# A change to a kernel

A Trainium2 kernel in raw Bass. Each change is traced through the code before it is run; then its result is given, and at the end why.

## The inputs

The reference program's inputs, by name, type and shape:

~~~text
L0_attn_x: float32 [4, 1024, 1024]
L0_attn_wq_w: float32 [1024, 1024]
L0_attn_wq_b: float32 [1024]
L0_attn_wk_w: float32 [1024, 256]
L0_attn_wk_b: float32 [256]
L0_attn_wv_w: float32 [1024, 256]
L0_attn_wv_b: float32 [256]
L0_attn_wo_w: float32 [1024, 1024]
L0_attn_wo_b: float32 [1024]
L0_ffn_router_w: float32 [4, 1024]
L0_ffn_A: float32 [4, 16, 1024]
L0_ffn_B: float32 [4, 1024, 16]
L0_c: float32 [4, 1024]
L0_wmod: float32 [1024, 6144]
~~~

## The kernel

This version passes the check below. Parts that the changes do not touch are left out, as marked.

~~~python
import math
from contextlib import ExitStack
from dataclasses import dataclass
from typing import Any
import concourse.bass as bass
from concourse import mybir
ALU = mybir.AluOpType
ACT = mybir.ActivationFunctionType
F32 = mybir.dt.float32
F32R = mybir.dt.float32r
BF16 = mybir.dt.bfloat16
AX_X = mybir.AxisListType.X
P = 128
EPS = 1e-5
GATE_FLOOR = 0.25
def is_int(i, value):
    return isinstance(i, int) and i == value
@dataclass
class Ahead:
    q_st: Any
    k_st: Any
    mx: Any
# ... lines 23 to 36 left out
AHEAD = 22
def put_rows(sp, q_st, slot, m_rows, landed):
    rows = q_st[96:98, slot, :, :].bitcast(F32).rearrange("h j (t b r) -> h b (j t) r", b=4, r=32)
    for b in range(4):
        sp.dma_start(rows[:, b, :, :], m_rows[32 * b:32 * b + 32, slot % 2, :]).then_inc(landed, 16)
# ... lines 42 to 67 left out
def adaln_block(nc, x, w_q, w_k, w_v, w_o, b_q, b_k, b_v, b_o, lora_in, lora_out, c_t, w_mod, ident_in, earlier_in, out):
    NTOK, D = x.shape
    NB = c_t.shape[2]
    S = NTOK // NB
    KT = D // P
    NKV = w_k.shape[1]
    HD = 32
    REP = D // NKV
    G = NKV // HD
    E = 4
    R = lora_out.shape[0] // E
    BLK = 512
    NBLK = NTOK // BLK
    KVT = NKV // P
    assert S == 2 * BLK and REP * HD == P and KT == 8 and NBLK == 8 and G == 8
    NIT = NB * G
    q_hi_d = nc.dram_tensor("q_hi_d", (NIT, P, S), F32, kind="Internal").ap()
    q_lo_d = nc.dram_tensor("q_lo_d", (NIT, P, S), F32, kind="Internal").ap()
    k_hi_d = nc.dram_tensor("k_hi_d", (NIT * HD, S), F32, kind="Internal").ap()
    k_lo_d = nc.dram_tensor("k_lo_d", (NIT * HD, S), F32, kind="Internal").ap()
    v_d = nc.dram_tensor("v_d", (NIT, P, S // P, HD), F32, kind="Internal").ap()
    att_d = nc.dram_tensor("att_d", (NIT, P, S), F32, kind="Internal").ap()
    mod_raw_d = nc.dram_tensor("mod_raw_d", (4, NB, D), F32, kind="Internal").ap()
    mod_gate_d = nc.dram_tensor("mod_gate_d", (4, NB, D), F32, kind="Internal").ap()
    with ExitStack() as whole:
        def keep(name, shape, dt):
            return whole.enter_context(nc.sbuf_tensor(name, shape, dt))
        def sem(name):
            return whole.enter_context(nc.semaphore(name))
# ... lines 97 to 108 left out
        s_ps = whole.enter_context(nc.psum_tensor("s_ps", [P, 2, S], F32))
# ... lines 110 to 121 left out
        back_ps = whole.enter_context(nc.psum_tensor("back_ps", [P, 4, 512], F32))
        def at(name, shape, dt, offset):
            return nc.alloc_sbuf_tensor_at(name, shape, dt, offset=offset)
        meet = Meet(at("a_f", [P, 2, KT, P], F32, q_at),
                    [at(f"a_hi{u}", [P, KT, P], F32R, q_at + (2 + 2 * u) * S * 4) for u in range(2)],
                    [at(f"a_lo{u}", [P, KT, P], F32R, q_at + (3 + 2 * u) * S * 4) for u in range(2)],
                    at("x_sb", [P, 4, D], F32, p_at),
                    at("bo", [P, D], F32, p_at + 4 * D * 4), at("ga", [P, NB, D], F32, p_at + 7 * D * 4),
                    at("mod_rows", [NB * KT, 2, P], F32, p_at + 22 * D * 4), at("down", [P, KT, P], F32, p_at + 5 * D * 4),
# ... lines 131 to 134 left out
                    [sem(f"up_in{u}") for u in range(2)], sem("up_step"), sem("a_hi_done"), sem("a_lo_done"),
# ... lines 136 to 140 left out
        with nc.Block() as block:
            @block.sync
            def _(sp):
                attention[0](sp)
                ending[0](sp)
            @block.gpsimd
            def _(pool):
                attention[1](pool)
                ending[1](pool)
            @block.scalar
            def _(act):
                attention[2](act)
                ending[2](act)
            @block.vector
            def _(dve):
                attention[3](dve)
                ending[3](dve)
            @block.tensor
            def _(pe):
                attention[4](pe)
                ending[4](pe)
def project(nc, x, w_q, w_k, w_v, b_q, b_k, b_v, c_t, w_mod, ident_in, ident,
            q_hi_d, q_lo_d, k_hi_d, k_lo_d, v_d, mod_raw_d, mod_gate_d, ahead, q_at, k_at, m_at):
    NTOK, D = x.shape
    NB = c_t.shape[2]
    KT = D // P
    NKV = w_k.shape[1]
    KVT = NKV // P
    HD = 32
    G = NKV // HD
    NW = D + 2 * NKV
    BLK = 512
    HALF = 256
    HT = HALF // P
    QG, KG, VG = KT, KVT, BLK // P
    NG = QG + KG + VG
    QK = QG + KG
    SLOTS = 4
    MOD_CHUNKS = 2 * KT
    W_CHUNKS = 2 * KT
    OBANKS = 4
    NBLK = NTOK // BLK
    PREPARE = {-1: [("fetch", 0)], 0: [("stats", 0)], 1: [("norm", 0)], 2: [("turn", 0, 0), ("turn", 0, 1)],
# ... lines 184 to 187 left out
    MODULATE = {-1: [("rows", 0)], 3: [("mod", 0), ("rows", 1)], 11: [("mod", 1)]}
    PREPARE_FIRST = {-1: [("fetch", 0)], 3: [("stats", 0)], 4: [("norm", 0)],
# ... lines 190 to 195 left out
    MODULATE_FIRST = {6: [("rows", 0)], 8: [("mod", 0), ("rows", 1)], 11: [("mod", 1)]}
    BESIDE_LAST = {2 + n // 2: [("scores", n - n % 2), ("scores", n - n % 2 + 1)] for n in range(AHEAD)}
    BESIDE_LAST[-1] = [("pairs",)]
    BESIDE_LAST[10].append(("negate",))
    LATE = {1 + n // 2: [("w", KT + n - n % 2), ("w", KT + n - n % 2 + 1)] for n in range(KT)}
    FIRST = [("stats", 0), ("norm", 0), ("stats", 1), ("norm", 1), ("modulate", 0), ("shift", 0)]
# ... lines 202 to 210 left out
    RING = [("mod", 0, kt) for kt in range(KT)]
# ... lines 212 to 214 left out
    def slot_of(item):
        return RING.index(item) % SLOTS
    def loaded(item):
        at = RING.index(item)
        return sum(32 if e[0] == "w" and e[1] >= KT else 16 for e in RING[at % SLOTS:at + 1:SLOTS])
    def tile_at(i, hf, kt):
        return 2 * kt + hf if is_int(i, -1) else i * (2 * KT) + ((2 + hf) * KT + kt)
    def bank_at(i, hf, kt):
        return hf if is_int(i, -1) else kt % 2
    def events(prepare, modulate, first=False, last=False):
        seen = []
# ... lines 226 to 237 left out
    def blocks(eng, do):
        do(0, 0, 0, events(True, True, True), 0)
        with eng.Fori(0, NBLK // 2 - 1) as n:
            do(n * 2 + 1, n, 1, events(True, False), None)
            do(n * 2 + 2, n + 1, 0, events(True, True), n + 1)
        do(NBLK - 1, NB - 1, 1, events(False, False, last=True), None)
    with ExitStack() as ctx:
        def sb(name, shape, dt):
            return ctx.enter_context(nc.sbuf_tensor(name, shape, dt))
        def sem(name):
            return ctx.enter_context(nc.semaphore(name))
        def at(name, shape, dt, offset):
            return nc.alloc_sbuf_tensor_at(name, shape, dt, offset=offset)
# ... lines 251 to 277 left out
        o_ps = ctx.enter_context(nc.psum_tensor("o_ps", [P, OBANKS, 512], F32))
# ... lines 279 to 314 left out
        def normed(i, hf):
            return xn1 if is_int(i, -1) and hf == 1 else xn
        with nc.Block() as block:
            @block.sync
            def _(sp):
                def fetch(half):
                    sp.wait_ge(turned, half * KT)
                    sp.dma_start(xn[:, :, :], x[bass.ds(half * HALF, HALF), :].rearrange("(t p) d -> p t d", p=P))\
                      .then_inc(x_in, 16)
# ... lines 324 to 414 left out
            def _(act):
# ... lines 416 to 423 left out
                def weights(ch):
                    slot, kt = slot_of(("w", ch)), ch % KT
                    act.wait_ge(stage_in[slot], loaded(("w", ch)))
                    cols = slice(0, D) if ch < KT else slice(D, NW)
                    nc.scalar.copy(w_hi[:, kt, cols], stage[:, slot, 0:cols.stop - cols.start])\
                      .then_inc(w_hi_done, 1)
# ... lines 430 to 459 left out
                blocks(act, do)
            @block.gpsimd
            def _(pool):
                def weights(ch):
                    slot, kt = slot_of(("w", ch)), ch % KT
                    pool.wait_ge(w_hi_done, ch + 1)
                    nc.gpsimd.tensor_tensor(w_lo[:, kt, D:NW], stage[:, slot, 0:NW - D],
                                            w_hi[:, kt, D:NW].bitcast(F32),
                                            ALU.subtract).then_inc(wkv_lo_done, 1)
                def do(i, b, par, evs, vec):
                    for ev in evs:
                        if ev[0] == "turn":
# ... lines 472 to 474 left out
                            pool.wait_ge(h_hi_done, tile + 1)
                            nc.gpsimd.tensor_tensor(h_lo[1 - par][:, kt, cols], h_f[:, bank_at(i, hf, kt), :],
                                                    h_hi[1 - par][:, kt, cols].bitcast(F32), ALU.subtract)\
                              .then_inc(h_lo_done, 1)
                        elif ev[0] == "w" and ev[1] >= KT:
                            weights(ev[1])
                        elif ev[0] == "group" and ev[1] < QK:
                            g = ev[1]
                            pool.wait_ge(o_hi_done, i * QK + (g + 1))
                            nc.gpsimd.tensor_tensor(o_lo[:, g % 2, :], o_f[:, g % 2, :],
                                                    o_hi[:, g % 2, :].bitcast(F32), ALU.subtract)\
                              .then_inc(o_lo_done, 1)
# ... lines 487 to 489 left out
            def _(dve):
# ... lines 491 to 495 left out
                dve.wait_ge(c_step, 2)
                nc.vector.tensor_tensor(cr[:, :, :], cs[:, :, :], ce[:, :, :], ALU.mult).then_inc(c_step, 1)
                dve.wait_ge(c_step, 3)
                nc.vector.tensor_copy(c_rep[:, :, :].rearrange("p k (b r) -> p k b r", b=NB),
                                      cr[:, :, :].unsqueeze(3).broadcast_to([P, KT, NB, 8])).then_inc(c_done, 1)
                def do(i, b, par, evs, vec):
                    for ev in evs:
# ... lines 503 to 518 left out
                        elif ev[0] == "norm":
# ... lines 520 to 523 left out
                            for t in range(HT):
                                xs = normed(i, ev[1])[:, t, :]
                                last = nc.vector.tensor_scalar(xs, xs, mv[:, t, 0:1], rstd[:, t:t + 1],
                                                               ALU.subtract, ALU.mult)
                            last.then_inc(xn_ready, 1)
                        elif ev[0] == "shift":
# ... lines 530 to 547 left out
                        elif ev[0] == "turn":
# ... lines 549 to 555 left out
                            nc.vector.tensor_scalar(h_f[:, bank, :], t_ps[:, bank, 0:HALF],
                                                    scale1[:, kt, bass.ds(at, 1)], shift[:, kt, bass.ds(at, 1)],
                                                    ALU.mult, ALU.add).then_inc(h_ready, 1)
                        elif ev[0] == "group":
                            g = ev[1]
# ... lines 561 to 588 left out
                        elif ev == ("mod", 1):
# ... lines 590 to 596 left out
                            dve.wait_ge(row_step, vec * 3 + 2)
                            nc.vector.scalar_tensor_tensor(mmax[:, :], mrow[:, :], 0.0, mmax[:, :], ALU.is_ge, ALU.mult)
                            nc.vector.scalar_tensor_tensor(mmin[:, :], mrow[:, :], 0.0, mmin[:, :], ALU.is_lt, ALU.mult)\
                              .then_inc(row_step, 1)
                            dve.wait_ge(row_step, vec * 3 + 3)
# ... lines 602 to 607 left out
                def modulate(c, kt):
                    item = ("mod", c, kt)
                    slot = slot_of(item)
                    pe.wait_ge(stage_in[slot], loaded(item))
                    for j in range(4):
                        last = nc.tensor.matmul((m_ps, m1_ps)[c][32 * j:32 * j + 32, 0:HALF], c_rep[:, kt, :],
                                                stage[:, slot, j * HALF:(j + 1) * HALF],
                                                start=kt == 0, stop=kt == KT - 1)
                    last.then_inc(stage_used, 1)
                def first_groups(kt):
                    pe.wait_ge(h_lo_done, 2 * kt + 2)
                    pe.wait_ge(wq_lo_done, kt + 1)
                    for g in range(OBANKS):
                        for n, (h, w) in enumerate(((h_hi, w_hi), (h_hi, w_lo), (h_lo, w_hi))):
                            last = nc.tensor.matmul(o_ps[:, g, :], w[:, kt, g * P:(g + 1) * P], h[0][:, kt, :],
                                                    start=kt == 0 and n == 0, stop=kt == KT - 1 and n == 2)
                        if kt == KT - 1:
                            last.then_inc(o_ready, 1)
# ... lines 626 to 711 left out
def attend(nc, ctx, x, w_o, b_o, lora_in, lora_out, mod_raw_d, mod_gate_d, ident, wo_hi, wo_lo, wo_f,
           q_hi_d, q_lo_d, k_hi_d, k_lo_d, v_d, att_d, ahead, two_sum, back_ps, meet, p_at):
    NIT, _, S = q_hi_d.shape
    HD = 32
    REP = P // HD
    KT = w_o.shape[0] // P
    D = w_o.shape[1]
    SCALE = float(HD) ** -0.5
    QW = 512
    NQW = S // QW
    HEADS = REP // NQW
    NPAIR = NIT * REP // HEADS
    NKT = S // P
    STEPS = NKT
    TILES = STEPS * REP
    STACK = 3 * HD
    ROWS = STACK + 2
    QR = 4
    NS = HEADS * NKT
    SUMS = 6
    USED_AT = {0: 1, 1: 1, 2: 2, 3: 3, 4: 4, 5: 5}
    LATE = (6, 7)
    TWO = 2
    HALF = REP // 2
    TWO_STEPS = (4, 7)
    SUM_STEP = 7
    DIVIDE_STEPS = (7, 1, 2)
    MAX_STEP = 5
    NUM_FIRST = 352
    LORA_SCALE = 4.0
    FIRST_STEP = STEPS - 3
    FIRST = [4, 4, 4, 5, 5, 5, 5, 4, 4, 4, 4]
    assert sum(FIRST) == 3 * KT * NQW
    WO = 256
    PIECES = KT * D // WO
    SPLIT_PAR = 1
    EXTRA = 2
    HIGH_STEP = 1
    COPY_STEP = 2
    LOW_STEP = 3
    TILE_STEP = 5
    THIRD = {False: 4, True: 16}
    THIRD_LAST = 28
# ... lines 755 to 757 left out
    START_PLAN = [(1, e) for e in range(AHEAD - NS, NS)] + [(2, e) for e in range(NS // 2)]
    START_STEPS = [3, 3, 2, 2, 2, 2, 2, 2]
    assert sum(START_STEPS) == len(START_PLAN)
    STEADY_PLAN = [(1, e) for e in range(NS // 2, NS)] + [(2, e) for e in range(NS // 2)]
    def piece_at(pair, par, two):
        if is_int(pair, EXTRA):
            return PIECES - 1, 2
        if par != SPLIT_PAR or is_int(pair, NPAIR - 1):
            return None
        return two, (1 if is_int(pair, 1) else two + 2)
    def below(i, value):
        return isinstance(i, int) and i < value
    def bank_of(par, piece, k):
        begin = THIRD[piece is not None]
        if begin <= k < TILES - 1:
            bank, stood = (1, 3, 0)[k % 3], (k - 3 if k > begin else None)
        else:
            bank, stood = (0 if k == TILES - 1 else k % 2), k - 2
        return (bank ^ par if bank < 2 else bank), stood
    def beside(pair, slot, s):
        if is_int(pair, 0):
            at = sum(START_STEPS[:s])
            part = START_PLAN[at:at + START_STEPS[s]]
        else:
            part = STEADY_PLAN[2 * s:2 * s + 2]
        return [(pair + by, (slot + by) % QR, e) for by, e in part
                if not isinstance(pair, int) or pair + by < NPAIR]
    def sb(name, shape, dt):
        return ctx.enter_context(nc.sbuf_tensor(name, shape, dt))
    def sem(name):
        return ctx.enter_context(nc.semaphore(name))
# ... lines 789 to 813 left out
    exp_done = sem("exp_done")
    num_done = sem("num_done")
    sum_done = sem("sum_done")
    sum_used = sem("sum_used")
# ... lines 818 to 827 left out
    def pairs(eng, do):
        for pair in range(QR):
            do(pair, pair, pair // 2)
        with eng.Fori(1, NPAIR // QR - 1) as n:
            for slot in range(QR):
                do(n * QR + slot, slot, n * 2 + slot // 2)
        for pair in range(NPAIR - QR, NPAIR):
            do(pair, pair % QR, pair // 2)
    def pairs_by_two(eng, do):
        for pair in range(QR):
            do(pair, pair % 2, pair // 2)
        with eng.Fori(QR // 2, (NPAIR - QR) // 2) as n:
            for par in range(2):
                do(n * 2 + par, par, n)
        for pair in range(NPAIR - QR, NPAIR):
            do(pair, pair % 2, pair // 2)
    def columns(w, n):
        return w.rearrange("p k (h c) -> p (k h) c", c=WO)[:, bass.ds(n, 1), :].rearrange("p o c -> p (o c)")
    def sync(sp):
        def load_q(pair, slot):
            for row, src in ((0, q_hi_d), (1, q_lo_d), (2, q_hi_d)):
                sp.dma_start(q_st[row * HD:(row + 1) * HD, slot, :, :].bitcast(F32),
                             src.rearrange("i (j d) s -> (i j) d s", d=HD)[bass.ds(pair * HEADS, HEADS)]
                             .rearrange("j d s -> d j s")).then_inc(q_in[slot], 16)
        def load_k(it, u):
            for row, src in ((0, k_hi_d), (1, k_hi_d), (2, k_lo_d)):
                sp.dma_start(k_st[row * HD:(row + 1) * HD, u, :].bitcast(F32), src[bass.ds(it * HD, HD), :])\
                  .then_inc(k_in[u], 16)
        def load_v(it, u):
            sp.dma_start(v_sb[:, u, :, :], v_d.rearrange("i p t c -> (i p) t c")[bass.ds(it * P, P)])\
              .then_inc(v_in[u], 16)
        def put_max(pair, slot):
            sp.wait_ge(m_turned, pair + 1)
            put_rows(sp, q_st, slot, m_rows, m_in)
        def store(pair, par):
            sp.wait_ge(a_ready, pair + 1)
            for h in range(NQW):
                sp.dma_start(att_d.rearrange("i p s -> (i p) s")[bass.ds(pair * (HEADS * HD), HEADS * HD),
                                                                 h * QW:(h + 1) * QW],
                             a_sb[h * HEADS * HD:(h + 1) * HEADS * HD, par, :]).then_inc(a_out[par], 16)
        def load_a(T):
            src = att_d.rearrange("i p s -> (i p) s")[0:KT * P, T * P:(T + 1) * P]
            sp.dma_start(meet.a_f[:, T % 2, :, :], src.rearrange("(k p) s -> p k s", p=P)).then_inc(meet.a_in[T % 2], 16)
# ... lines 871 to 874 left out
        def do(pair, slot, it):
# ... lines 876 to 882 left out
            if slot % 2 == 1 and not is_int(it, NIT - 1):
                if not below(pair, 2):
                    sp.wait_ge(num_done, (pair - 1) * STEPS)
                load_v(it + 1, 1 - u)
            if is_int(pair, 0):
# ... lines 888 to 893 left out
            if is_int(pair, NPAIR - 2):
                sp.wait_ge(num_done, pair * STEPS)
                for v in range(2):
                    sp.dma_start(meet.mod_rows[:, v, :], mod_raw_d[1 + v].rearrange("b (k p) -> (b k) p", p=P))\
                      .then_inc(meet.mod_in, 16)
                sp.dma_start(meet.up_hi[:, 0, :].bitcast(F32), mod_gate_d[3, 0, :].partition_broadcast(P))\
                  .then_inc(meet.up_in[0], 16)
            if not (below(pair, 2) or is_int(pair, NPAIR - 1)):
                store(pair - 2, slot % 2)
            if not is_int(pair, NPAIR - 1):
                put_max(pair + 1, (slot + 1) % QR)
            else:
# ... lines 906 to 910 left out
                sp.wait_ge(sum_done, pair * SUMS + 1)
                sp.wait_ge(num_done, pair * STEPS + 2)
                for T in range(4):
                    sp.dma_start(meet.x_sb[:, T, :], x[T * P:(T + 1) * P, :]).then_inc(meet.x_in[T], 16)
                sp.wait_ge(two_done, pair * HALF + REP)
                sp.wait_ge(num_done, pair * STEPS + 3)
                sp.dma_start(meet.bo[:, :], b_o[0, :].partition_broadcast(P)).then_inc(meet.bo_in, 16)
                sp.dma_start(meet.down[:, :, :], lora_in).then_inc(meet.down_in, 16)
                store(pair - 2, slot % 2)
                sp.wait_ge(sum_done, pair * SUMS + 2)
                sp.wait_ge(num_done, pair * STEPS + 5)
                for n in range(2):
                    sp.dma_start(meet.up_w[n * P // 2:(n + 1) * P // 2, :], lora_out).then_inc(meet.up_w_in, 16)
                for b in range(2):
                    sp.dma_start(meet.ga[:, b, :], mod_gate_d[0, b, :].partition_broadcast(P)).then_inc(meet.ga_in[b], 16)
# ... lines 926 to 930 left out
    def gpsimd(pool):
        nc.gpsimd.memset(ones[:, :], 1.0).then_inc(consts, 1)
        def merge(pair):
            pool.wait_ge(num_done, pair * STEPS + STEPS)
            pool.sem_inc(waited_pool, 1)
            nc.gpsimd.dma_start(p_t[:, LATE[1], :, :].rearrange("p c q -> p (c q)"),
                                p_t[:, LATE[0], :, :].rearrange("p c q -> p (c q)"), accum_op=ALU.add)\
              .then_inc(merged, 16)
        def join(pair, par):
            pool.wait_ge(merged, pair * 16 + 16)
            pool.wait_ge(sum_done, pair * SUMS + SUMS)
            pool.sem_inc(waited_pool, 1)
            nc.gpsimd.dma_start(p_sum[:, par, :, :].rearrange("p c q -> p (c q)"),
                                p_t[:, LATE[1], :, :].rearrange("p c q -> p (c q)"), accum_op=ALU.add)\
              .then_inc(joined, 16)
        def add_half(pair, par):
            half = p_sum[:, par, 0:HALF, :]
            pool.wait_ge(two_done, pair * HALF + HALF)
            pool.wait_ge(sum_done, pair * SUMS + 5)
            nc.gpsimd.tensor_tensor(half, half, two_sum[:, 0:HALF, :], ALU.add).then_inc(sum_done, 1)
        def do(pair, slot, it):
            if not below(pair, 1):
                merge(pair - 1)
                add_half(pair - 1, (slot - 1) % 2)
            total = p_sum[:, slot % 2, :, :]
            pool.wait_ge(exp_done, pair * TILES + 2 * REP)
            if not below(pair, 2):
                pool.wait_ge(sum_used, pair - 1)
            nc.gpsimd.tensor_tensor(total, p_t[:, 0, :, :], p_t[:, 1, :, :], ALU.add).then_inc(sum_done, 1)
            if not below(pair, 1):
                join(pair - 1, (slot - 1) % 2)
            made = 1
            if not is_int(pair, NPAIR - 1):
                for kt in (TWO, TWO + 1):
                    pool.wait_ge(exp_done, pair * TILES + (kt + 1) * REP)
                    pool.wait_ge(sum_done, pair * SUMS + made)
                    nc.gpsimd.tensor_tensor(total[:, HALF:REP, :], total[:, HALF:REP, :], p_t[:, kt, HALF:REP, :], ALU.add)\
                      .then_inc(sum_done, 1)
                    made += 1
            if not below(pair, 2):
                divide(pair - 2, slot % 2)
            for kt in (4, 5):
                pool.wait_ge(exp_done, pair * TILES + (kt + 1) * REP)
                pool.wait_ge(sum_done, pair * SUMS + made)
                nc.gpsimd.tensor_tensor(total, total, p_t[:, kt, :, :], ALU.add).then_inc(sum_done, 1)
                made += 1
        def divide(pair, par):
            pool.wait_ge(rden_step, pair * 2 + 2)
            pool.wait_ge(num_taken, pair + 1)
            if not below(pair, 2):
                pool.wait_ge(a_out[par], (pair - par) * (8 * NQW))
            nc.gpsimd.tensor_tensor(a_sb[:, par, :], rden[:, :], num_sb[:, par, :], ALU.mult).then_inc(a_ready, 1)
        pairs(pool, do)
        divide(NPAIR - 2, NPAIR % 2)
        pool.wait_ge(meet.up_w_in, 32)
        nc.gpsimd.tensor_scalar(meet.up_w[:, :], meet.up_w[:, :], LORA_SCALE, None, ALU.mult).then_inc(meet.up_step, 1)
        pool.wait_ge(meet.up_step, 1)
        pool.wait_ge(meet.up_in[0], 16)
        pool.wait_ge(num_done, (NPAIR - 1) * STEPS + 6)
        nc.gpsimd.tensor_tensor(meet.up_f[:, :], meet.up_hi[:, 0, :].bitcast(F32), meet.up_w[:, :], ALU.mult)\
          .then_inc(meet.up_step, 1)
        pool.wait_ge(meet.up_step, 2)
        nc.gpsimd.tensor_copy(meet.up_hi[:, 0, :], meet.up_f[:, :]).then_inc(meet.up_step, 1)
        divide(NPAIR - 1, (NPAIR - 1) % 2)
    def scalar(act):
        def split(n, count):
            if is_int(count, 1):
                act.wait_ge(wo_in, 16)
            nc.scalar.copy(columns(wo_hi, n), columns(wo_f, n)).then_inc(wo_hi_done, 1)
        def await_bank(pair):
            if not below(pair, 2):
                act.wait_ge(den_taken, pair - 1)
        def copy_piece(n):
            nc.scalar.copy(wo_ps, columns(wo_f, n)).then_inc(wo_copied, 1)
        def tile_hi(T):
            act.wait_ge(meet.a_in[T], 16)
            nc.scalar.copy(meet.a_hi[T][:, :, :], meet.a_f[:, T, :, :]).then_inc(meet.a_hi_done, 1)
        def max_hi(pair, slot):
            act.wait_ge(max_done, pair * NS + NS)
            if not below(pair, 2):
                act.wait_ge(m_turned, pair - 1)
            nc.scalar.copy(m_parts[:, slot % 2, 0:NS], mx[:, slot % 2, 0, :]).then_inc(m_hi_done, 1)
            act.wait_ge(m_hi_done, pair + 1)
            nc.scalar.activation(mx[:, slot % 2, 1, :], m_parts[:, slot % 2, 0:NS].bitcast(F32), ACT.Copy, scale=-1.0)\
              .then_inc(m_back_done, 1)
        def take_num(pair, par, part):
            cols = slice(0, NUM_FIRST) if part == 0 else slice(NUM_FIRST, QW)
            if part == 0:
                act.wait_ge(num_done, pair * STEPS + STEPS)
                if not below(pair, 2):
                    act.wait_ge(a_ready, pair - 1)
            copied = nc.scalar.copy(num_sb[:, par, cols], num_ps[:, cols])
            if part == 1:
                copied.then_inc(num_taken, 1)
        def do(pair, par, two):
            for s in range(STEPS):
                if not below(pair, 1):
                    act.wait_ge(num_done, (pair - 1) * STEPS + (s + 1))
                    if s in USED_AT:
                        act.wait_ge(sum_done, (pair - 1) * SUMS + USED_AT[s])
                    if s in (TWO, TWO + 1):
                        act.wait_ge(two_done, (pair - 1) * HALF + HALF)
                    if s == LATE[0]:
                        act.wait_ge(merged, (pair - 1) * 16 + 16)
                    if s == LATE[1]:
                        act.wait_ge(joined, (pair - 1) * 16 + 16)
                piece = piece_at(pair, par, two)
                if piece and s == HIGH_STEP:
# ... lines 1039 to 1058 left out
    def vector(dve):
        def maximum(pair, slot, e):
            if e == 0 and not below(pair, 2):
                dve.wait_ge(m_lo_done, pair - 1)
            dve.wait_ge(s_ready, pair * NS + (e + 1))
            nc.vector.tensor_reduce(mx[:, slot % 2, 0, e:e + 1], s_ps[:, e % 2, :], AX_X, ALU.max)\
              .then_inc(max_done, 1)
        def max_lo(pair, slot):
            dve.wait_ge(m_back_done, pair + 1)
            nc.vector.tensor_reduce(m_parts[:, slot % 2, NS:2 * NS].bitcast(F32),
                                    mx[:, slot % 2, :, :].rearrange("p s e -> p e s"), AX_X, ALU.add)\
              .then_inc(m_lo_done, 1)
        def turn_max(pair, slot):
            dve.wait_ge(m_lo_done, pair + 1)
            if not below(pair, 2):
                dve.wait_ge(m_in, pair * 64 - 64)
            nc.vector.transpose(m_rows[:, slot % 2, :], m_parts[:, slot % 2, :].bitcast(F32)).then_inc(m_turned, 1)
        def add_two(pair, c):
            dve.wait_ge(exp_done, pair * TILES + ((TWO + 1) * REP + c + 1))
            if c == 0 and not below(pair, 1):
                dve.wait_ge(sum_done, pair * SUMS)
            nc.vector.tensor_reduce(two_sum[:, c, :], p_t[:, TWO:TWO + 2, c, :].rearrange("p s q -> p q s"),
                                    AX_X, ALU.add).then_inc(two_done, 1)
        def divide(pair, piece):
            if piece == 0:
                dve.wait_ge(sum_used, pair + 1)
                if is_int(pair, NPAIR - 1):
                    dve.wait_ge(late_used, 1)
                nc.vector.transpose(den_t[:, :, :].rearrange("p c r -> p (c r)"), den_ps[:, :])\
                  .then_inc(den_taken, 1)
            elif piece == 1:
                dve.wait_ge(den_taken, pair + 1)
                nc.vector.reciprocal(rden_c[:, :], den_t[:, :, 0]).then_inc(rden_step, 1)
            else:
                dve.wait_ge(rden_step, pair * 2 + 1)
                if not below(pair, 1):
                    dve.wait_ge(a_ready, pair)
                nc.vector.transpose(rden[:, :], rden_c[:, :].unsqueeze(2).broadcast_to([P, QW // 32, 32]))\
                  .then_inc(rden_step, 1)
        def split(n, count):
            dve.wait_ge(wo_hi_done, count)
            dve.wait_ge(wo_copied, count)
            nc.vector.tensor_tensor(columns(wo_lo, n), wo_ps, columns(wo_hi, n).bitcast(F32), ALU.subtract)\
              .then_inc(wo_lo_done, 1)
        def tile_lo(T):
            dve.wait_ge(meet.a_hi_done, T + 1)
            nc.vector.tensor_tensor(meet.a_lo[T][:, :, :], meet.a_f[:, T, :, :], meet.a_hi[T][:, :, :].bitcast(F32),
                                    ALU.subtract).then_inc(meet.a_lo_done, 1)
        def do(pair, slot, it):
            for s in range(STEPS):
                piece = piece_at(pair, slot % 2, it)
                if piece and s == LOW_STEP:
# ... lines 1111 to 1135 left out
    def tensor(pe):
# ... lines 1137 to 1167 left out
        def add_num(pair, slot, s):
            pe.wait_ge(exp_done, pair * TILES + (s * REP + REP))
            if s == 0:
                if slot % 2 == 0:
                    pe.wait_ge(v_in[slot // 2], (pair - slot) * (16 // QR) + 16)
                if not below(pair, 1):
                    pe.wait_ge(num_taken, pair)
            for c in range(REP):
                last = nc.tensor.matmul(num_ps[c * HD:(c + 1) * HD, :], v_sb[:, slot // 2, s, :],
                                        p_t[:, s, c, :], start=s == 0, stop=s == NKT - 1)
            last.then_inc(num_done, 1)
        def add_sum(pair, par):
            last = is_int(pair, NPAIR - 1)
# ... lines 1181 to 1191 left out
        def add_two(pair):
            pe.wait_ge(two_done, pair * HALF + REP)
            for c in range(REP):
                nc.tensor.matmul(den_ps[c * HD:(c + 1) * HD, :], ones[:, :], two_sum[:, c, :],
                                 start=False, stop=False)
            for kt in LATE:
                for c in range(REP):
                    done = nc.tensor.matmul(den_ps[c * HD:(c + 1) * HD, :], ones[:, :], p_t[:, kt, c, :],
                                            start=False, stop=kt == LATE[-1])
            done.then_inc(late_used, 1)
        def after(pair, slot, it, s):
            return (pair, slot, it, s + 1) if s < STEPS - 1 else (pair + 1, (slot + 1) % QR, it + (slot % 2), 0)
        def first_tile(begin, end):
            if begin == 0:
# ... lines 1206 to 1217 left out
        def do(pair, slot, it):
            for s in range(STEPS):
                before = (pair, slot, s - 1) if s else (pair - 1, (slot - 1) % QR, STEPS - 1)
                if not (below(pair, 1) and s == 0):
                    add_num(*before)
# ... lines 1223 to 1228 left out
                coming = after(pair, slot, it, s)
                last = is_int(pair, NPAIR - 1) and s == STEPS - 1
                ahead_of = 0
                if is_int(pair, NPAIR - 1) or (is_int(pair, NPAIR - 2) and s >= FIRST_STEP):
                    part = (pair - (NPAIR - 2)) * STEPS + s - FIRST_STEP
                    begin, ahead_of = sum(FIRST[:part]), FIRST[part]
                    first_tile(begin, begin + ahead_of // 2)
# ... lines 1236 to 1249 left out
        pairs(pe, do)
        add_num(NPAIR - 1, QR - 1, STEPS - 1)
        add_sum(NPAIR - 1, (NPAIR - 1) % 2)
        add_two(NPAIR - 1)
    return sync, gpsimd, scalar, vector, tensor
def finish(nc, ctx, x, earlier_in, ident, wo_hi, wo_lo, att_d, mod_gate_d, out,
           s_ps, back_ps, meet, q_at, k_at, p_at):
    NTOK, D = x.shape
    KT = D // P
    NB = mod_gate_d.shape[1]
    G = att_d.shape[0] // NB
    E = 4
    ER = meet.up_w.shape[0] // 2
    R = ER // E
    NT = NTOK // P
    TPB = NT // NB
    HW = 512
    XR = 4
    def at(name, shape, dt, offset):
        return nc.alloc_sbuf_tensor_at(name, shape, dt, offset=offset)
    small_at = [q_at + 7 * D * 4]
    def small(name, shape, dt):
        begin = small_at[0]
        small_at[0] = begin + -(-4 * math.prod(shape[1:]) // 32) * 32
        assert small_at[0] <= q_at + 8 * D * 4
        return at(name, shape, dt, begin)
    def sem(name):
        return ctx.enter_context(nc.semaphore(name))
    a_f, a_hi, a_lo, x_sb, bo, ga = meet.a_f, meet.a_hi, meet.a_lo, meet.x_sb, meet.bo, meet.ga
    mod_rows, down, up_w, up_f, up_hi = meet.mod_rows, meet.down, meet.up_w, meet.up_f, meet.up_hi
    up_lo = at("up_lo", [2 * ER, NB, D], F32R, p_at + 12 * D * 4)
    x1 = at("x1", [P, XR, D], F32, p_at + 16 * D * 4)
# ... lines 1282 to 1285 left out
    earlier = small("earlier", [P, E, E], F32)
# ... lines 1287 to 1309 left out
    MID_T = slice(P, 2 * P)
    STEPS = 9
    bo_in = meet.bo_in
    mod_in = meet.mod_in
    ga_in = meet.ga_in
    down_in, up_in, up_step = meet.down_in, meet.up_in, meet.up_step
    earlier_loaded = sem("earlier_loaded")
    mod_ready = sem("mod_ready")
# ... lines 1318 to 1329 left out
    xn_ready = sem("xn2_ready")
# ... lines 1331 to 1350 left out
    def slots(eng, do, more):
        for t in range(TPB):
            do(t, 0, t)
        with eng.Fori(1, NB) as b:
            for t in range(TPB):
                do(b * TPB + t, b, t)
        for t in range(more):
            do(NT + t, NB, t)
    A, B, C = NT - 3, NT - 2, NT - 1
    ACT_KT = range(0, KT // 2)
    DVE_KT = range(KT // 2, KT)
    def half_ps(T, half):
        o_halves = [o_ps[:, n // 2, n % 2 * HW:(n % 2 + 1) * HW] for n in range(4)]
        return ((d_ps, o_halves[0]), (o_halves[1], d_ps), (o_halves[3], o_halves[0]))[T - A][half]
    def last_mid_ps(T):
        return o_ps[:, T - B, 0:ER + E]
    LAG = 4
    BEFORE = 3
    def tile_of(slot, b, t, lag):
        if isinstance(slot, int) and not 0 <= slot - lag < NT:
            return None
        return slot - lag, (b if t >= lag else b - 1), (t - lag) % TPB
    def batch(table, b):
        return table[:, bass.ds(b, 1), :].rearrange("p b n -> p (b n)")
    def sync(sp):
        for u in range(XR):
            sp.sem_inc(y_out[u], 16)
        def tables(slot):
            if slot == 1:
                sp.dma_start(earlier[:, :, :], earlier_in).then_inc(earlier_loaded, 16)
                for b in range(1, NB):
                    sp.dma_start(up_hi[:, b, :].bitcast(F32), mod_gate_d[3, b, :].partition_broadcast(2 * ER))\
                      .then_inc(up_in[1], 16)
                for b in range(2, NB):
                    sp.dma_start(ga[:, b, :], mod_gate_d[0, b, :].partition_broadcast(P)).then_inc(ga_in[1], 16)
        def do(slot, b, t):
            now = tile_of(slot, b, t, 0)
            if now and not (isinstance(now[0], int) and now[0] < 4):
                T, b, t = now
                u = t % 2
                sp.wait_ge(a_lo_done, T - 1)
                src = att_d.rearrange("i p s -> (i p) s")[bass.ds(b * (G * P), G * P), t * P:(t + 1) * P]
                sp.dma_start(a_f[:, u, :, :], src.rearrange("(k p) s -> p k s", p=P)).then_inc(a_in[u], 16)
                sp.wait_ge(x1_ready, T - 3)
                sp.dma_start(x_sb[:, t % 4, :], x[bass.ds(T * P, P), :]).then_inc(x_in[t % 4], 16)
        def both(slot, b, t):
            do(slot, b, t)
            if isinstance(slot, int):
                tables(slot)
            old = tile_of(slot, b, t, LAG + 1)
            if old:
                store(old)
        def store(old):
            T, _, t = old
            sp.wait_ge(y_ready, T * 2 + 2)
            sp.dma_start(out[bass.ds(T * P, P), :], x1[:, t % XR, :]).then_inc(y_out[t % XR], 16)
        slots(sp, both, LAG)
        for half in range(2):
            sp.wait_ge(y_ready, C * 2 + half + 1)
            sp.dma_start(out[C * P:(C + 1) * P, half * HW:(half + 1) * HW],
                         x1[:, C % XR, half * HW:(half + 1) * HW]).then_inc(y_out[C % XR], 16)
        for u in range(XR):
            sp.wait_ge(y_out[u], 16 * NT // XR + (32 if u == C % XR else 16))
    def gpsimd(pool):
        def do(slot, b, t):
            now = tile_of(slot, b, t, 0)
            if now and not (isinstance(now[0], int) and now[0] < 2):
                T, b, t = now
                u = t % 2
                pool.wait_ge(a_hi_done, T + 1)
                nc.gpsimd.tensor_tensor(a_lo[u][:, :, :], a_f[:, u, :, :], a_hi[u][:, :, :].bitcast(F32),
                                        ALU.subtract).then_inc(a_lo_done, 1)
            if is_int(slot, 2):
                pool.wait_ge(a_lo_done, 3)
                pool.wait_ge(xn_ready, 1)
                nc.gpsimd.memset(up_lo[ER:2 * ER, :, :].bitcast(F32), 0.0).then_inc(up_step, 1)
                pool.wait_ge(up_step, 4)
                up_low(0)
            if isinstance(slot, int) and 3 <= slot < 2 + NB:
                bb = slot - 2
                if bb == 1:
                    pool.wait_ge(up_in[1], 16 * (NB - 1))
                nc.gpsimd.tensor_tensor(up_f[:, :], up_hi[:, bb, :].bitcast(F32), up_w[:, :], ALU.mult)\
                  .then_inc(up_step, 1)
                pool.wait_ge(up_step, 3 * bb + 3)
                nc.gpsimd.tensor_copy(up_hi[:, bb, :], up_f[:, :]).then_inc(up_step, 1)
                pool.wait_ge(up_step, 3 * bb + 4)
                up_low(bb)
        def up_low(bb):
            nc.gpsimd.tensor_tensor(up_lo[0:ER, bb, :], up_f[0:ER, :], up_hi[0:ER, bb, :].bitcast(F32),
                                    ALU.subtract).then_inc(up_step, 1)
            pool.wait_ge(up_step, 3 * bb + 5)
        slots(pool, do, 0)
    def scalar(act):
        act.wait_ge(consts, 1)
        nc.scalar.activation(std[:, :], eps[:, 0:1], ACT.Sqrt, bias=eps[:, 0:1]).then_inc(table_loaded, 1)
        def do(slot, b, t):
            now = tile_of(slot, b, t, 0)
            if now and not (isinstance(now[0], int) and now[0] < 2):
                T, _, tt = now
                u = tt % 2
                act.wait_ge(a_in[u], (T - u) * 8 + 16)
                act.wait_ge(o_ready, T * 2 - 2)
                nc.scalar.copy(a_hi[u][:, :, :], a_f[:, u, :, :]).then_inc(a_hi_done, 1)
            now = tile_of(slot, b, t, 2)
            if now:
                if is_int(now[0], 0):
                    act.wait_ge(table_loaded, 1)
                act.wait_ge(var_done, now[0] + 1)
                nc.scalar.activation(std[:, :], mv[:, 1:2], ACT.Sqrt, bias=eps[:, 0:1]).then_inc(std_done, 1)
            now = tile_of(slot, b, t, 3)
            if now:
                act.wait_ge(low_ready, now[0] + 1)
                nc.scalar.activation(ex[:, :], low[:, :], ACT.Exp).then_inc(ex_done, 1)
                if is_int(now[0], A):
                    nc.scalar.activation(root[:, :], eps[:, 0:1], ACT.Sqrt, bias=eps[:, 0:1])
            now = tile_of(slot, b, t, 2)
            if now:
                T, bb, tt = now
                act.wait_ge(mod_ready, 1)
                if is_int(T, 0):
                    act.wait_ge(meet.a_ready, att_d.shape[0] * 2)
                act.wait_ge(turned, T + 1)
                for kt in range(KT):
                    last = nc.scalar.activation(h_t[:, tt % 2, kt, :], t_ps[:, kt * P:(kt + 1) * P],
                                                ACT.Identity, bias=batch(shift2, bb)[:, kt:kt + 1],
                                                scale=batch(scale2, bb)[:, kt:kt + 1])
                    if is_int(T, B):
                        last.then_inc(h_act, 1)
                if not is_int(T, B):
                    last.then_inc(h_ready, 1)
            now = tile_of(slot, b, t, 3)
            if now:
                T, _, tt = now
                act.wait_ge(gmid_turned, T + 1)
                if not is_int(T, 0):
                    act.wait_ge(gmid_lo_done, T)
                nc.scalar.copy(gmid_t[:, tt % 2, :], g_ps[:, MID_T])
                nc.scalar.copy(gmid_f[ER:2 * ER, :], g_ps[ER:2 * ER, MID_T]).then_inc(gmid_taken, 1)
        slots(act, do, 1)
        act.wait_ge(var_done, C + 1)
        nc.scalar.activation(std[:, :], mv[:, 1:2], ACT.Sqrt, bias=eps[:, 0:1]).then_inc(std_done, 1)
        act.wait_ge(turned_half, 1)
        for kt in ACT_KT:
            nc.scalar.activation(h_t[:, C % 2, kt, :], t_ps[:, kt * P:(kt + 1) * P], ACT.Identity,
                                 bias=shift2[:, NB - 1, kt:kt + 1], scale=scale2[:, NB - 1, kt:kt + 1]).then_inc(h_act, 1)
        for T in (B, C):
            act.wait_ge(low_ready, T + 1)
            nc.scalar.activation(ex[:, :], low[:, :], ACT.Exp).then_inc(ex_done, 1)
            act.wait_ge(gmid_turned, T + 1)
            act.wait_ge(gmid_lo_done, T)
            nc.scalar.copy(gmid_t[:, T % 2, :], g_ps[:, MID_T])
            nc.scalar.copy(gmid_f[ER:2 * ER, :], g_ps[ER:2 * ER, MID_T]).then_inc(gmid_taken, 1)
    def vector(dve):
# ... lines 1505 to 1511 left out
        def do(slot, b, t):
            now = tile_of(slot, b, t, 2)
            if now:
# ... lines 1515 to 1522 left out
                dve.wait_ge(o_taken, T + 1)
                nc.vector.tensor_tensor(xs, xs, batch(ga, bb), ALU.mult).then_inc(ln_step, 1)
                dve.wait_ge(ln_step, T * 3 + 1)
                dve.wait_ge(x_in[tt % 4], (T - tt % 4) * 4 + 16)
# ... lines 1527 to 1537 left out
                if not is_int(T, 0):
                    dve.wait_ge(turned, T)
                nc.vector.tensor_scalar(xn[:, :], xs, mv[:, 0:1], rstd[:, :], ALU.subtract, ALU.mult)\
                  .then_inc(xn_ready, 1)
            late = tile_of(slot, b, t, 5)
# ... lines 1543 to 1556 left out
        def gmid_low(T, tt):
            dve.wait_ge(gmid_taken, T + 1)
            nc.vector.tensor_tensor(gmid_t[ER:2 * ER, tt % 2, :], gmid_f[ER:2 * ER, :],
                                    gmid_t[ER:2 * ER, tt % 2, :].bitcast(F32), ALU.subtract)\
              .then_inc(gmid_lo_done, 1)
        def step(ins, T, n):
            ins.then_inc(r_step, 1)
            dve.wait_ge(r_step, T * STEPS + n)
        logit = mid[:, ER:ER + E]
        def take_mid(T):
            if is_int(T, 0):
                dve.wait_ge(earlier_loaded, 16)
            dve.wait_ge(mid_ready, T + 1)
            mid_ps = last_mid_ps(T) if isinstance(T, int) and T >= B else g_ps[:, 0:ER + E]
            step(nc.vector.tensor_copy(mid[:, :], mid_ps), T, 1)
        def rank_logits(T):
            rows = logit.unsqueeze(2).broadcast_to([P, E, E])
            cols = logit.unsqueeze(1).broadcast_to([P, E, E])
            nc.vector.tensor_tensor(above[:, :, :], cols, rows, ALU.is_gt)
            nc.vector.tensor_tensor(tied[:, :, :], cols, rows, ALU.is_equal)
            step(nc.vector.tensor_reduce(top[:, :], logit, AX_X, ALU.max), T, 2)
            nc.vector.tensor_scalar(low[:, :], logit, top[:, 0:1], None, ALU.subtract).then_inc(low_ready, 1)
            step(nc.vector.tensor_tensor(tied[:, :, :], tied[:, :, :], earlier[:, :, :], ALU.mult), T, 3)
            step(nc.vector.tensor_tensor(above[:, :, :], above[:, :, :], tied[:, :, :], ALU.add), T, 4)
            step(nc.vector.tensor_reduce(rank[:, :], above[:, :, :], AX_X, ALU.add), T, 5)
        def gates(T):
            dve.wait_ge(ex_done, T + 1)
            step(nc.vector.scalar_tensor_tensor(wts[:, :], rank[:, :], 2.0, ex[:, :], ALU.is_lt, ALU.mult), T, 6)
            step(nc.vector.reduce_sum(total[:, :], wts[:, :], AX_X), T, 7)
            step(nc.vector.reciprocal(top[:, :], total[:, :]), T, 8)
            step(nc.vector.tensor_scalar(gate[:, :], wts[:, :], top[:, 0:1], None, ALU.mult), T, STEPS)
            if not is_int(T, 0):
                dve.wait_ge(gmid_turned, T)
            for n in range(2):
                last = nc.vector.tensor_tensor(gmid[:, n, :].rearrange("p (e r) -> p e r", e=E),
                                               mid[:, 0:ER].rearrange("p (e r) -> p e r", e=E),
                                               gate[:, :].unsqueeze(2).broadcast_to([P, E, R]), ALU.mult)
            last.then_inc(gmid_ready, 1)
        def add(now, half):
            T, _, tt = now
            cols = slice(half * HW, (half + 1) * HW)
            dve.wait_ge(d_ready, T * 2 + (half + 1))
            nc.vector.tensor_tensor(x1[:, tt % XR, cols], d_ps[:, :], x1[:, tt % XR, cols], ALU.add)\
              .then_inc(y_ready, 1)
        def half_x1(half):
            cols = slice(half * HW, (half + 1) * HW)
            xs = x1[:, C % XR, cols]
            dve.wait_ge(o_ready, C * 2 + half + 1)
            nc.vector.tensor_tensor(xs, o_ps[:, C % 2, cols], bo[:, cols], ALU.add).then_inc(half_step, 1)
            dve.wait_ge(half_step, half * 4 + 1)
            nc.vector.tensor_tensor(xs, xs, ga[:, NB - 1, cols], ALU.mult).then_inc(half_step, 1)
            dve.wait_ge(half_step, half * 4 + 2)
            nc.vector.tensor_tensor(xs, xs, x_sb[:, C % 4, cols], ALU.add).then_inc(half_step, 1)
            dve.wait_ge(half_step, half * 4 + 3)
            nc.vector.bn_stats(stats[:, half, :], xs).then_inc(half_step, 1)
        def last_add(T, half):
            xs = x1[:, T % XR, half * HW:(half + 1) * HW]
            dve.wait_ge(d_ready, T * 2 + half + 1)
            nc.vector.tensor_tensor(xs, half_ps(T, half), xs, ALU.add).then_inc(y_ready, 1)
# ... lines 1616 to 1627 left out
        for half in range(2):
            cols = slice(half * HW, (half + 1) * HW)
            nc.vector.tensor_scalar(xn[:, cols], x1[:, C % XR, cols], mv[:, 0:1], rstd[:, :], ALU.subtract, ALU.mult)\
              .then_inc(xn_half, 1)
        add((A - 1, NB - 1, (A - 1) % TPB), 1)
# ... lines 1633 to 1635 left out
        for kt in DVE_KT:
            nc.vector.tensor_scalar(h_t[:, C % 2, kt, :], t_ps[:, kt * P:(kt + 1) * P], scale2[:, NB - 1, kt:kt + 1],
                                    shift2[:, NB - 1, kt:kt + 1], ALU.mult, ALU.add).then_inc(h_dve, 1)
        rank_logits(B)
        gates(B)
# ... lines 1641 to 1651 left out
    def tensor(pe):
# ... lines 1653 to 1666 left out
        def experts_half(now, half):
            T, bb, tt = now
            if half == 0:
                if is_int(T, 0):
                    pe.wait_ge(up_step, 5)
                if is_int(tt, TPB - 1) and isinstance(T, int):
                    pe.wait_ge(up_step, 3 * NB + 2)
                pe.wait_ge(gmid_lo_done, T + 1)
            if not (is_int(T, 0) and half == 0):
                pe.wait_ge(y_ready, T * 2 + half)
            pe.sem_inc(waited_pe, 1)
            for n, table in enumerate((up_hi, up_lo)):
                last = nc.tensor.matmul(d_ps[:, :], gmid_t[:, tt % 2, :],
                                        batch(table, bb)[:, half * HW:(half + 1) * HW],
                                        start=n == 0, stop=n == 1)
            last.then_inc(d_ready, 1)
        def do(slot, b, t):
# ... lines 1684 to 1710 left out
            if turn:
                T = turn[0]
# ... lines 1713 to 1720 left out
            if mids:
                T = mids[0]
# ... lines 1723 to 1728 left out
        def last_experts(T, half):
            for n, table in enumerate((up_hi, up_lo)):
                last = nc.tensor.matmul(half_ps(T, half), gmid_t[:, T % 2, :], table[:, NB - 1, half * HW:(half + 1) * HW],
                                        start=n == 0, stop=n == 1)
            last.then_inc(d_ready, 1)
        def turn_gates(T):
            pe.wait_ge(gmid_ready, T + 1)
            pe.wait_ge(gmid_taken, T)
            nc.tensor.transpose(g_ps[:, MID_T], gmid[:, :, :].rearrange("p n r -> p (n r)"), ident[:, :])\
              .then_inc(gmid_turned, 1)
# ... lines 1739 to 1772 left out
        for half in range(2):
            last_experts(C, half)
    return sync, gpsimd, scalar, vector, tensor
def kernel(L0_attn_x, L0_attn_wq_w, L0_attn_wq_b, L0_attn_wk_w, L0_attn_wk_b, L0_attn_wv_w, L0_attn_wv_b,
           L0_attn_wo_w, L0_attn_wo_b, L0_ffn_router_w, L0_ffn_A, L0_ffn_B, L0_c, L0_wmod):
# ... lines 1778 to 1780 left out
    def tiles(a):
        return np.ascontiguousarray(a.reshape(-1, P, a.shape[-1]).transpose(1, 0, 2))
# ... lines 1783 to 1805 left out
    args = {n: nc.dram_tensor(n, a.shape, mybir.dt.from_np(a.dtype), kind="ExternalInput").ap()
            for n, a in arrays.items()}
    out = nc.dram_tensor("out", (bsz * s, d), F32, kind="ExternalOutput").ap()
# ... lines 1809 to 1812 left out
~~~

## The check

Each version is built for the chip and then run in the instruction-level simulator with its race detector on. The run must end, and the outputs must be finite and agree with the reference within bounds. A version can fail by a data race, a semaphore race, a deadlock, NaN or inf, wrong values, a read of memory that it has not written, or a refusal by the build. The simulator fills memory that was never written with NaN and refuses most reads of bytes that still belong to an earlier tile.

## Change 1, to the kernel above

~~~diff
--- before.py
+++ after.py
@@ -984,13 +984,6 @@
         divide(NPAIR - 2, NPAIR % 2)
         pool.wait_ge(meet.up_w_in, 32)
         nc.gpsimd.tensor_scalar(meet.up_w[:, :], meet.up_w[:, :], LORA_SCALE, None, ALU.mult).then_inc(meet.up_step, 1)
-        pool.wait_ge(meet.up_step, 1)
-        pool.wait_ge(meet.up_in[0], 16)
-        pool.wait_ge(num_done, (NPAIR - 1) * STEPS + 6)
-        nc.gpsimd.tensor_tensor(meet.up_f[:, :], meet.up_hi[:, 0, :].bitcast(F32), meet.up_w[:, :], ALU.mult)\
-          .then_inc(meet.up_step, 1)
-        pool.wait_ge(meet.up_step, 2)
-        nc.gpsimd.tensor_copy(meet.up_hi[:, 0, :], meet.up_f[:, :]).then_inc(meet.up_step, 1)
         divide(NPAIR - 1, (NPAIR - 1) % 2)
     def scalar(act):
         def split(n, count):
@@ -1421,8 +1414,14 @@
                 nc.gpsimd.tensor_tensor(a_lo[u][:, :, :], a_f[:, u, :, :], a_hi[u][:, :, :].bitcast(F32),
                                         ALU.subtract).then_inc(a_lo_done, 1)
             if is_int(slot, 2):
+                pool.wait_ge(up_step, 1)
+                pool.wait_ge(meet.up_in[0], 16)
+                nc.gpsimd.tensor_tensor(up_f[:, :], up_hi[:, 0, :].bitcast(F32), up_w[:, :], ALU.mult).then_inc(up_step, 1)
+                pool.wait_ge(up_step, 2)
+                nc.gpsimd.tensor_copy(up_hi[:, 0, :], up_f[:, :]).then_inc(up_step, 1)
                 pool.wait_ge(a_lo_done, 3)
                 pool.wait_ge(xn_ready, 1)
+                pool.wait_ge(up_step, 3)
                 nc.gpsimd.memset(up_lo[ER:2 * ER, :, :].bitcast(F32), 0.0).then_inc(up_step, 1)
                 pool.wait_ge(up_step, 4)
                 up_low(0)
~~~

### Trace

1. The diff, in order.
   - Hunk 1 (`attend.gpsimd` tail) removes three waits (`up_step` 1, `up_in[0]` 16, `num_done` (NPAIR-1)*STEPS+6), the product into `meet.up_f`, a wait on `up_step` 2, and the rounding copy into `meet.up_hi[:, 0, :]`.
   - Hunk 2 (`finish.gpsimd`, slot 2) adds the same product and copy after the `a_lo` subtraction, with the waits on `up_step` 1, `up_in[0]` 16 and `up_step` 2. The `num_done` wait does not move.
   - Hunk 2 also adds a wait on `up_step` 3 before the memset of `up_lo`.
   - No allocation, tag, shape or PSUM bank changes.

2. Names and operands. `finish` has `mod_rows, down, up_w, up_f, up_hi = meet.mod_rows, meet.down, ...` and `down_in, up_in, up_step = meet.down_in, meet.up_in, meet.up_step` ahead of the function, so the new lines act on the same objects. The product takes two SBUF inputs and an SBUF output. The copy reads `up_f` and writes `up_hi`, SBUF to SBUF. The bb >= 1 lines in slots 3 to 5 have the identical form with `bb` in place of 0. No PSUM operand reaches GpSimd, which the Trainium skill's PSUM page forbids.

3. How often the added block runs. `slots` calls `do(t, 0, t)` for t = 0..7 with Python integers. S = 1024 and NTOK = 4096 give NB = 4, and TPB is 8. Inside `Fori` the slot is an expression, so `is_int(slot, 2)` is false there. The block is emitted once, at slot 2, where `now` is (2, 0, 2) and u = 0.

4. Counting `up_step`, whose printed increments all come from Pool:
   - `tensor_scalar` on `up_w`: 1, still in attention.
   - product: 2; copy: 3; memset: 4; `up_low(0)`: 5.
   - bb = 1 product: 6, waited as 3*1+3; copy: 7, waited as 3*1+4; `up_low`: 8, waited as 3*1+5.
   - bb = 3 product: 12, copy: 13, `up_low`: 14, which is 3*NB+2 = 14 in `experts_half`.

   The order of increments is what it was. Each of the waits on 1, 2, 3, 4 and 5 comes before the next increment is issued, so no later increment can satisfy an earlier wait. The count holds at every trip.

5. Question: does losing `pool.wait_ge(num_done, (NPAIR - 1) * STEPS + 6)` leave the write of `up_f` unordered with matmul reads of `p_t`? That wait suggests that `up_f` overlies `p_t` slot 5. One slot holds REP*QW*4 = 4*512*4 = 8192 bytes, which is 2*D*4 with D = 1024, so slot 5 spans p_at + 10*D*4 to 12*D*4. The address of `up_f` is in left-out lines of `adaln_block`.

   Pool now does the write after `divide(NPAIR - 1, ...)`, which has `pool.wait_ge(num_taken, pair + 1)`, that is NPAIR. The increment of `num_taken` comes from ACT's `take_num` part 1, and part 0 of that pair waits `num_done` >= (NPAIR-1)*STEPS + STEPS. The last `add_num` must therefore have finished before `num_taken` reaches NPAIR. Eight steps are covered where the removed wait asked for six, and every slot of `p_t` is covered for this reader.

6. Other readers and writers of the same bytes. Slot 5 of `p_t` is also read by Pool's own sum with kt = 5, which increments `sum_done` as the pair's last sum. In the old order the `up_f` write already followed that read on Pool; the new write follows it at greater distance, with `divide` between. That `divide` waits `rden_step` (NPAIR-1)*2+2. DVE's chain for it begins with `dve.wait_ge(sum_used, pair + 1)`; the PE side of that is in left-out lines of `add_sum`. For the read itself, `up_f` has [2*ER, D] rows written by the core that owns those partitions, and the cores split partitions alike in both instructions. A core finishes its share of the sum before it starts its share of the product, but that is no wait; what orders the read before the write is likely the chain behind the `rden_step` wait. The exp writes of slot 5 precede the matmul that reads them through `exp_done`, so step 5 covers them too.

7. Question: could something in slots 0 to 2 overwrite `up_w`, raw `up_hi[:, 0, :]` or `up_f` now that they are used later? In the passing version `up_low(0)` at slot 2 reads `up_f` and `up_hi[0:ER, 0, :]`, and slots 3 to 5 read `up_w`. All three regions thus had to survive until slot 2 already. The SP loads in `tables(1)` write `up_hi[:, b, :]` for b = 1..3 only, and `ga` for b = 2, 3. `up_lo` starts at p_at + 12*D*4 and its rows are not touched by the product. Lifetime alone brings no new overlap.

8. Question: can the product read `up_hi[:, 0, :]` before it is loaded? SP issues that load at pair NPAIR-2 with `.then_inc(meet.up_in[0], 16)`, and the added block keeps `pool.wait_ge(meet.up_in[0], 16)`. It is the only printed DMA on that semaphore; loads for b >= 1 use `up_in[1]`. The Trainium skill's DMA page says that the full 16 means all data has landed. `up_w` is waited through `up_step` 1, whose instruction itself follows `meet.up_w_in` 32.

9. Pool to Pool dependences. The skill's GPSIMD page warns that consecutive Pool instructions are no barrier between cores. Product to copy has `up_step` 2. Copy to `up_low(0)` has `up_step` 3 and then 4. `up_low(0)` to the bb = 1 product that rewrites `up_f` has the wait on 3*0+5 = 5. Nothing is read before its producer's count.

10. Question: can a reader reach `up_hi[:, 0, :]` before it is rounded? `experts_half` for T = 0 waits `up_step` 5. Copy is count 3, and PE's queue keeps later experts behind that wait. Other possible waiters on 2 or 3 in left-out lines of `tensor`, `vector` and `sync` cannot be judged.

11. Deadlock. The added waits need a Pool increment from attention, an SP load from attention, and Pool's own two results. Ahead of them at slot 2 stands only `a_hi_done` 3, which ACT gives after `o_ready` 2 and `a_in[0]`. The printed PE wait on `up_step` 5 sat behind the same `a_hi_done` 3 and `xn_ready` 1 in the old order, so no printed wait gains a new predecessor in a cycle. `divide(NPAIR - 1)` no longer stands behind the product, which can only bring `a_ready` earlier. Its own guards, `rden_step`, `num_taken` and `a_out`, are within the function and are intact. Its write of `a_sb` therefore does not depend on the removed waits.

12. Weighing. The riskiest new access is the write of `up_f` without its `num_done` wait. It is closed by `pool.wait_ge(num_taken, pair + 1)` in the final `divide`, resting on `act.wait_ge(num_done, pair * STEPS + STEPS)`. Counts, lifetimes and dependences otherwise agree with the printed code. What remains is a left-out waiter on a low `up_step` value. The forecast is a pass.

Verdict before the run: it passes the check (chance of passing: 91 in 100).

### Result

The version passed the check.

## Why change 1 passed

A near version failed with a data race:

~~~text
RaceCondition: Serialization hazard (Pool instruction with Q7 core 4 writing SBUF partitions 64-79 then Pool instruction with Q7 core 0 writing SBUF partitions 64-79): the earlier instruction is Pool instruction #798 and engine Pool is only synchronized with Pool instructions through #797 when the current instruction issues; two Q7 cores both reading, or both writing, the same 16 SBUF partitions at the same time can corrupt data and hang the Pool engine (seen on trn2 hardware). Make the Pool engine wait for the earlier instruction's completion before it issues the current one.
Earlier instruction:
[cut]
~~~

From that version to this one:

~~~diff
--- before.py
+++ after.py
@@ -1422,4 +1422,5 @@
                 pool.wait_ge(a_lo_done, 3)
                 pool.wait_ge(xn_ready, 1)
+                pool.wait_ge(up_step, 3)
                 nc.gpsimd.memset(up_lo[ER:2 * ER, :, :].bitcast(F32), 0.0).then_inc(up_step, 1)
                 pool.wait_ge(up_step, 4)
~~~

The place most likely to break is the zero fill `nc.gpsimd.memset(up_lo[ER:2 * ER, :, :]...)`. `up_w` has P rows, so `ER` is 64 and this operand starts at partition 64. Q7 cores are counted from an operand's start, so core 0 of the memset writes partitions 64-79. The moved `nc.gpsimd.tensor_copy(up_hi[:, 0, :], up_f[:, :])` starts at partition 0, so its core 4 writes 64-79. Two different cores would write the same 16 partitions, although the tiles differ.

`pool.wait_ge(up_step, 3)`, met only by the copy's increment, makes Pool wait for it. The near version lacks just that line, and its message names core 4 then core 0 on 64-79. Pool was synchronised only through #797, and the earlier instruction is #798. The message is cut, but the one added line makes the memset wait for the copy alone, so the pair is the copy and the memset: the product would be #797, awaited through `up_step` 2.

The kernel before the change had the copy in attention. There `pool.wait_ge(a_lo_done, 3)`, met by the later slot-2 subtraction on Pool, already put the memset behind it. After the move that subtraction precedes the copy, so the same wait no longer covers it. The rule that decides the case comes from the message; the GPSIMD page warns only of a read of another core's write.

On a chip. No chip run of this version is shown, and a pass in the simulator leaves that open.

The trace in hindsight. Step 9 came nearest: it listed `up_step` 3 between the copy and `up_low(0)`, but for stale reads. No step weighed the memset's start at partition 64 against the copy's start at 0, so the line's real purpose was missed. The recount of `up_step` holds: 5 after `up_low(0)`, 8 after bb = 1, 14 after bb = 3. Step 5's `num_taken` argument also holds in the printed lines. Step 5 rested on the unprinted address of `up_f`, step 6 partly on `add_sum`, and step 10 left waiters in `tensor`, `vector` and `sync` open. The pass settles in the simulator that none of these breaks this version.

To carry over. When Pool instructions are moved so that one comes directly before a Pool instruction whose operand starts at another partition, check that Pool waits for the earlier one's completion, even if the tiles differ; a wait that covered it before the move may now be met by an instruction ahead of it.
